# A change to a kernel

A Trainium2 kernel in raw Bass. Each change is traced through the code before it is run; then its result is given, and at the end why.

## The inputs

From the reference program:

~~~python
kernel_name = 'mk_macaron_d1_jaxref_r8_0ead74'
~~~

The reference program's inputs, by name, type and shape:

~~~text
L0_attn_x: float32 [32, 256, 128]
L0_attn_W_in: float32 [772, 128]
L0_attn_conv_w: float32 [512, 4]
L0_attn_conv_b: float32 [512]
L0_attn_dt_bias: float32 [4]
L0_attn_A_log: float32 [4]
L0_attn_Dskip: float32 [4]
L0_attn_norm_w: float32 [256]
L0_attn_W_out: float32 [128, 256]
L0_attn_ln_g: float32 [128]
L0_attn_ln_b: float32 [128]
L0_ffn_Wr: float32 [128, 8]
L0_ffn_br: float32 [8]
L0_ffn_W1: float32 [8, 128, 256]
L0_ffn_b1: float32 [8, 256]
L0_ffn_W2: float32 [8, 256, 128]
L0_ffn_b2: float32 [8, 128]
~~~

## The kernel

This version passes the check below. Parts that the changes do not touch are left out, as marked.

~~~python
from contextlib import ExitStack
import concourse.bass as bass
from concourse import mybir
ALU = mybir.AluOpType
ACT = mybir.ActivationFunctionType
AX = mybir.AxisListType
F32 = mybir.dt.float32
BF16 = mybir.dt.bfloat16
I32 = mybir.dt.int32
ENGINE = mybir.EngineType
P = 128
D = 128
D_INNER = 256
NHEADS = 4
HEADDIM = D_INNER // NHEADS
NSTATE = 128
D_CONV = 4
NEXP = 8
FF = 256
EPS = 1e-5
SEQ = 256
CH = SEQ // P
BW = 4
TW = BW * CH
ROWS_BOUND = (2 * TW * P + NEXP * (P - 1)) // P
GROUP = 4
IN_FLIGHT = 3
RING = GROUP * IN_FLIGHT
NB = -(-ROWS_BOUND // RING) * RING
GROUPS = NB // GROUP
ROUNDS = NB // RING
ZCOL, XCOL, DTCOL = 0, D_INNER, 2 * D_INNER + 2 * NSTATE
NPROJ = DTCOL + NHEADS
MAGIC = 0x5F3759DF
HUGE = 3.0e38
class Chain:
    def __init__(self, eng, sem, base):
        self.eng, self.sem, self.base, self.k = eng, sem, base, 0
# ... lines 39 to 41 left out
    def settle(self):
        self.eng.wait_ge(self.sem, self.base + self.k)
    def link(self, ins):
        self.mark(ins)
        yield
        self.settle()
def advance(side, pieces=1):
    for _ in range(pieces):
        next(side, None)
def finish(side):
    for _ in side:
        pass
RSQRT_STEPS = 12
DISPATCH_STEPS = 2 * TW + 1 + RSQRT_STEPS + 30
MIX0_STEPS = 3 * TW + 2 * RSQRT_STEPS + 17
SCAN_STEPS = 2 * BW + 1 + RSQRT_STEPS
COMBINE_STEPS = TW
def build_program(nc, x, w_in_t, conv_w, conv_b, dt_bias, a_log, dskip, norm_w, w_out_t,
                  ln_g, ln_b, wr, br, w1, b1, w2, b2, out):
    n_seq = x.shape[0]
    NT = n_seq * SEQ // P
    NW = NT // TW
# ... lines 64 to 66 left out
    sorted_in = [nc.dram_tensor(f"sorted_in{p}", [NB * P, D], F32, kind="Internal").ap() for p in range(2)]
    sorted_out = [nc.dram_tensor(f"sorted_out{p}", [NB * P, D], F32, kind="Internal").ap() for p in range(2)]
    cs_dram = nc.dram_tensor("cs_rows", [CH * BW * NHEADS, P], F32, kind="Internal").ap()
    with ExitStack() as ctx:
        def sb(name, shape, dt=F32):
            return ctx.enter_context(nc.sbuf_tensor(name, shape, dt))
        def sem(name):
            return ctx.enter_context(nc.semaphore(name))
        ident = sb("ident", [P, P])
        upper = sb("upper", [P, P])
        below_bf = sb("below_bf", [P, P], BF16)
        ones = sb("ones", [P, P])
        ones_bf = sb("ones_bf", [P, P], BF16)
        causal = sb("causal", [P, 3, P])
# ... lines 81 to 86 left out
        w_out_sb = sb("w_out_sb", [P, 2, D])
        conv_w_sb = sb("conv_w_sb", [P, 4, D_CONV])
        conv_b_sb = sb("conv_b_sb", [P, 4])
        dtb_sb = sb("dtb_sb", [P, NHEADS])
# ... lines 91 to 100 left out
        X = sb("X", [P, NT, D])
# ... lines 102 to 152 left out
        cs_t = sb("cs_t", [P, CH * BW * NHEADS])
        ncs_t = sb("ncs_t", [P, CH, BW, NHEADS])
        cs_r = sb("cs_r", [CH * BW * NHEADS, P])
        csb = sb("csb", [P, CH, BW * NHEADS, P])
        acc = sb("acc", [P, 2, 2 * SEQ])
        xbc = sb("xbc", [P, 4, BW * SEQ])
        zs = sb("zs", [P, 2, BW * SEQ])
        xdt = sb("xdt", [P, 2, CH, NHEADS, HEADDIM])
        gm = sb("gm", [P, 2, 3, P])
        decay = sb("decay", [P, 2, 3 * NHEADS * P])
        yz = sb("yz", [P, 2, 2, SEQ])
        sq = sb("sq", [P, 2, SEQ])
        ss = sb("ss", [P, 2, SEQ])
        o_sb = sb("o_sb", [P, BW, 2 * D + 2 * 64])
        bank = [ctx.enter_context(nc.psum_tensor(f"bank{i}", [P, 512], F32)) for i in range(8)]
        def per_pass(name):
            return [sem(f"{name}_pass{p}") for p in range(2)]
        def per_group(name):
            return [[sem(f"{name}_pass{p}_group{s}") for s in range(IN_FLIGHT)] for p in range(2)]
        weights_loaded = sem("weights_loaded")
        pool_consts = sem("pool_consts")
        pool_fill = sem("pool_fill")
        sorted_zeroed = sem("sorted_zeroed")
        fixed_dve = sem("fixed_dve")
# ... lines 177 to 227 left out
        p_zs = sem("p_zs")
        b_chain = sem("b_chain")
        b_T = sem("b_T")
        b_G = sem("b_G")
        b_xdt = sem("b_xdt")
        b_gm = sem("b_gm")
        b_decay = sem("b_decay")
        b_mix = sem("b_mix")
        b_Y = sem("b_Y")
        b_yz = sem("b_yz")
        b_sq = sem("b_sq")
        b_ss = sem("b_ss")
        b_O = sem("b_O")
        b_o = sem("b_o")
        b_x = sem("b_x")
        WEIGHT_DMAS = 17
        POOL_CONSTS = 10
        def consts_ready(eng):
            eng.wait_ge(weights_loaded, 16 * WEIGHT_DMAS)
            eng.wait_ge(pool_consts, POOL_CONSTS)
            eng.wait_ge(fixed_dve, 3)
            eng.wait_ge(fixed_act, 1)
        def step_past(eng, marker):
            eng.sem_inc(marker, 1)
# ... lines 252 to 254 left out
        def decay_view(s):
            first = s[:, 0:NHEADS * SEQ].rearrange("p (h l) -> p h l", h=NHEADS)
            second = s[:, NHEADS * SEQ:].rearrange("p (h l) -> p h l", h=NHEADS)
            return first, second
        FIRST, LOOP_FROM, LOOP_TO, LAST = -2, 2, NW - 2, NW + 1
        def has(v):
            return not isinstance(v, int) or 0 <= v < NW
        def count(v):
            return min(max(v, 0), NW) if isinstance(v, int) else v
        def wait_past(eng, semaphore, value):
            if not isinstance(value, int) or value > 0:
                eng.wait_ge(semaphore, value)
        def run_steps(eng, step):
            for k in range(FIRST, LOOP_FROM):
                step(k)
            with eng.Fori(LOOP_FROM, LOOP_TO) as k:
                step(k)
            for k in range(LOOP_TO, LAST + 1):
                step(k)
        block = ctx.enter_context(nc.Block())
        @block.sync
        def _(sp):
# ... lines 277 to 326 left out
            def experts(v, p, next_v):
                wait_sp(gathered[p], 256 * v)
                coming = experts_of(p, IN_FLIGHT)
                for g in range(GROUPS):
                    ahead = g + IN_FLIGHT
                    if ahead == GROUPS and next_v is not None:
                        sources_ready(next_v, 1 - p)
                        coming = experts_of(1 - p, 0)
                    store(v, p, g)
                    if ahead < GROUPS:
                        load(p, ahead, coming)
                        if ahead + 1 < GROUPS:
                            coming = experts_of(p, ahead + 1)
                    elif next_v is not None:
                        load(1 - p, ahead - GROUPS, coming)
                        if ahead + 1 < GROUPS + IN_FLIGHT:
                            coming = experts_of(1 - p, ahead + 1 - GROUPS)
            def step(k):
                if has(k + 1):
                    if not has(k - 2):
                        first_loads(k + 1, 0)
                    experts(k + 1, 0, None)
                if has(k - 2):
                    wait_sp(c_x[1], TW * (k - 1))
                    sp.dma_start(out_rows[:, bass.ds((k - 2) * TW, TW), :],
                                 X[:, bass.ds((k - 2) * TW, TW), :]).then_inc(out_stored, 16)
                if has(k + 3) and not (isinstance(k, int) and k < 0):
                    load_x(k + 3)
                if has(k - 1):
                    first_loads(k - 1, 1)
                    experts(k - 1, 1, k + 2 if has(k + 2) else None)
            for k in range(FIRST, LOOP_FROM):
                step(k)
# ... lines 360 to 365 left out
        def _(pool):
            pool.memset(wr_pad[:], 0.0).then_inc(pool_fill, 1)
            pool.memset(yg[:], 0.0).then_inc(pool_fill, 1)
            pool.memset(ident[:], 0.0).then_inc(pool_consts, 1)
            pool.memset(ones[:], 1.0).then_inc(pool_consts, 1)
            pool.memset(ones_bf[:], 1.0).then_inc(pool_consts, 1)
            pool.memset(causal[:, 1, :], 1.0).then_inc(pool_consts, 1)
            pool.wait_ge(pool_consts, 4)
            pool.affine_select(out=ident[:], in_=ident[:], compare_op=ALU.not_equal, fill=1.0, base=0,
                               pattern=[[-1, P]], channel_multiplier=1).then_inc(pool_consts, 1)
            for dst in (upper[:], causal[:, 0, :], causal[:, 2, :]):
                pool.affine_select(out=dst, in_=ones[:], compare_op=ALU.is_ge, fill=0.0, base=0,
                                   pattern=[[1, P]], channel_multiplier=-1).then_inc(pool_consts, 1)
            pool.affine_select(out=below_bf[:], in_=ones_bf[:], compare_op=ALU.is_ge, fill=0.0, base=-1,
                               pattern=[[1, P]], channel_multiplier=-1).then_inc(pool_consts, 1)
            def numbers(dst, parts, base, pattern, n):
                if n:
                    pool.wait_ge(pool_fill, 2 + 2 * n)
                pool.iota(itmp[0:parts, 0:dst.free_size()], pattern=pattern, base=base,
                          channel_multiplier=0).then_inc(pool_fill, 1)
                pool.wait_ge(pool_fill, 3 + 2 * n)
                pool.tensor_copy(dst, itmp[0:parts, 0:dst.free_size()]).then_inc(pool_fill, 1)
            numbers(expert_rev[:].rearrange("p i e -> p (i e)"), P, NEXP, [[0, TW], [-1, NEXP]], 0)
            numbers(tile_start[:].rearrange("p e j -> p (e j)"), P, 0, [[0, NEXP], [P, TW]], 1)
            numbers(block_no[:].rearrange("p k e -> p (k e)"), 1, 0, [[1, NB], [0, NEXP]], 2)
            pool.memset(not_first[:], 1.0).then_inc(pool_fill, 1)
            pool.wait_ge(pool_fill, 9)
            pool.memset(not_first[:, :, 0:1], 0.0).then_inc(pool_consts, 1)
            pool.wait_ge(sorted_zeroed, 16 * 2 * -(-NB // (2 * TW)))
            def scatter(v, p):
                pool.wait_ge(d_plan[p], v + 1)
                wait_past(pool, e_T[p], v * NB)
                step_past(pool, pool_past)
                for k in range(2):
                    for i in range(TW):
                        pool.indirect_dma_start(
                            out=sorted_in[p], out_offset=bass.IndirectOffsetOnAxis(ap=idx[:, p, k, i:i + 1], axis=0),
                            in_=xn[:, p, i, :], in_offset=None).then_inc(scattered[p], 16)
            def gather(v, p, other):
                for s in range(IN_FLIGHT):
                    pool.wait_ge(y_stored[p][s], 16 * ROUNDS * (v + 1))
                wait_past(pool, c_x[p], TW * v)
                wait_past(pool, c_x[1 - p], TW * count(other))
                step_past(pool, pool_past)
                for k in range(2):
                    for i in range(TW):
                        pool.indirect_dma_start(
                            out=yg[:, k, i, :], out_offset=None, in_=sorted_out[p],
                            in_offset=bass.IndirectOffsetOnAxis(ap=idx[:, p, k, i:i + 1], axis=0)).then_inc(gathered[p], 16)
            def step(k):
                if has(k - 2):
                    gather(k - 2, 1, k + 1)
                if has(k + 1):
                    gather(k + 1, 0, k - 1)
                if has(k - 1):
                    scatter(k - 1, 1)
                if has(k + 2):
                    scatter(k + 2, 0)
            run_steps(pool, step)
        @block.scalar
        def _(act):
            act.wait_ge(weights_loaded, 16 * WEIGHT_DMAS)
            act.activation(aneg_sb[:], aneg_sb[:], ACT.Exp).then_inc(fixed_act, 1)
            consts_ready(act)
            def route(v, p):
                for half in range(2):
                    act.wait_ge(d_T[p], 2 * v + half + 1)
                    act.activation(xnT[:, 512 * half:512 * half + 512], bank[6][:], ACT.Copy).then_inc(d_xT[p], 1)
                    yield
                act.wait_ge(d_margin[p], v + 1)
                act.activation(ex[:], dm[:], ACT.Exp).then_inc(d_exp[p], 1)
            def prepare(v):
                for half in range(2):
                    act.wait_ge(m_T, 2 * v + half + 1)
                    act.activation(unT[:, 512 * half:512 * half + 512], bank[6][:], ACT.Identity,
                                   bias=lnb_sb[:], scale=lng_sb[:]).then_inc(m_uT, 1)
                    yield
                act.wait_ge(m_abs, v + 1)
                act.activation(dte[:], dta[:], ACT.Exp, scale=-1.0).then_inc(m_exp, 1)
                yield
                act.wait_ge(m_one, v + 1)
                act.activation(dtl[:], dtu[:], ACT.Ln).then_inc(m_log, 1)
                yield
                act.wait_ge(m_csT, v + 1)
                wait_past(act, cs_loaded, 16 * v)
                act.activation(cs_r[:], bank[7][0:CH * BW * NHEADS, 0:P], ACT.Copy).then_inc(m_csr, 1)
                act.wait_ge(m_csr, v + 1)
                act.dma_start(cs_dram, cs_r[:]).then_inc(cs_stored, 16)
                yield
                act.wait_ge(cs_stored, 16 * (v + 1))
                act.dma_start(csb[:].rearrange("p c k l -> p (c k l)"),
                              cs_dram.rearrange("r l -> (r l)").partition_broadcast(P)).then_inc(cs_loaded, 16)
            def experts(v, p, done, side, at):
                for q in range(2):
                    wait_past(act, e_Y[q], NB * done[q])
                def take_x(b):
                    act.wait_ge(e_T[p], v * NB + b + 1)
                    if b >= 2:
                        act.wait_ge(e_H[p], v * NB + b - 1)
                    act.activation(xbT[:, b % 2, :], bank[b % 2][:, 0:P], ACT.Copy).then_inc(e_xT[p], 1)
                def hidden(b):
                    act.wait_ge(e_H[p], v * NB + b + 1)
                    if b >= 2:
                        act.wait_ge(e_Y[p], v * NB + b - 1)
                    for f in range(2):
                        ins = act.activation(hb[:, b % 2, f, :], bank[2 + b % 2][:, P * f:P * f + P], ACT.Relu,
                                             bias=w1b[:, b % RING, FF + f:FF + f + 1])
                    ins.then_inc(e_h[p], 1)
                take_x(0)
                for b in range(NB):
                    if b + 1 < NB:
                        take_x(b + 1)
                    hidden(b)
                    advance(side, at.count(b))
                finish(side)
            def project(w):
                def silu(k):
# ... lines 483 to 485 left out
                for q in range(2):
                    for i in range(4):
# ... lines 488 to 491 left out
                        act.activation(acc[:, k % 2, :], bank[k % 4][:], ACT.Identity, bias=conv_b_sb[:, i:i + 1],
                                       scale=conv_w_sb[:, i, D_CONV - 1:D_CONV]).then_inc(p_acc, 1)
                        if k >= 1:
                            silu(k - 1)
# ... lines 496 to 500 left out
            def mixer(w, side):
                def decays(j):
                    if j == 0:
                        act.wait_ge(cs_loaded, 16 * (w + 1))
                    wait_past(act, b_Y, BW * w + j - 1)
                    first, second = decay_view(decay[:, j % 2, :])
                    for h in range(NHEADS):
                        act.activation(first[:, h, :].rearrange("p (c l) -> p c l", c=CH),
                                       csb[:, :, j * NHEADS + h, :], ACT.Exp,
                                       bias=ncs_t[:, 0, j, h:h + 1]).then_inc(b_decay, 1)
                    for h in range(NHEADS):
                        act.activation(second[:, h, :], csb[:, 1, j * NHEADS + h, :], ACT.Exp,
                                       bias=ncs_t[:, 1, j, h:h + 1]).then_inc(b_decay, 1)
                def square(j):
                    act.wait_ge(b_yz, BW * w + j + 1)
                    wait_past(act, b_ss, BW * w + j)
                    act.activation(sq[:], yz[:, j % 2], ACT.Square).then_inc(b_sq, 1)
                def take_out(j):
                    act.wait_ge(b_O, BW * w + j + 1)
                    act.activation(o_sb[:, j, :], bank[4 + j % 2][:, 0:2 * D + 2 * 64], ACT.Copy).then_inc(b_o, 1)
                project(w)
                advance(side)
                decays(0)
                advance(side)
                wait_past(act, b_x, TW * w)
                for j in range(BW):
                    if j + 1 < BW:
                        decays(j + 1)
                    square(j)
                    if j >= 1:
                        take_out(j - 1)
                    if j == 1:
                        advance(side)
                take_out(BW - 1)
                finish(side)
            def step(k):
                side = route(k - 1, 1) if has(k - 1) else iter(())
                if has(k + 1):
                    experts(k + 1, 0, (count(k + 1), count(k - 1)), side, ROUTE_AT)
                finish(side)
                side = route(k + 2, 0) if has(k + 2) else iter(())
                if has(k):
                    mixer(k, side)
                finish(side)
                side = prepare(k + 1) if has(k + 1) else iter(())
                if has(k - 1):
                    experts(k - 1, 1, (count(k + 2), count(k - 1)), side, PREPARE_AT)
                finish(side)
            ROUTE_AT = (8, 9, 15)
            PREPARE_AT = (14, 16, 17, 18, 22)
            run_steps(act, step)
        @block.tensor
        def _(pe):
            consts_ready(pe)
            def small_banks_free(plans0, plans1, prepared):
                wait_past(pe, d_plan[0], count(plans0))
                wait_past(pe, d_plan[1], count(plans1))
                wait_past(pe, m_chain, count(prepared) * MIX0_STEPS)
                wait_past(pe, m_csr, count(prepared))
            def route(v, p, used):
                small_banks_free(*used)
                for half in range(2):
                    if half == 1:
                        pe.wait_ge(d_xT[p], 2 * v + 1)
                    pe.wait_ge(d_xn[p], TW * v + 4 * half + 4)
                    for i in range(4):
                        mm = pe.transpose(bank[6][:, P * i:P * i + P], xn[:, p, 4 * half + i, :], ident[:])
                    mm.then_inc(d_T[p], 1)
                    yield
                for half in range(2):
                    pe.wait_ge(d_xT[p], 2 * v + half + 1)
                    for i in range(4 * half, 4 * half + 4):
                        mm = pe.matmul(bank[7][:, 64 * i:64 * i + 64], xnT[:, P * i:P * i + P], wr_pad[:],
                                       start=True, stop=True)
                mm.then_inc(d_logits[p], 1)
                yield
                pe.wait_ge(d_chosen[p], v + 1)
                by_expert = chosen[:].rearrange("p i e -> p e i")
                pe.matmul(bank[6][:, 0:64], below_bf[:], by_expert, start=True, stop=True)
                pe.matmul(bank[6][:, 64:128], ones_bf[:], by_expert, start=True, stop=True).then_inc(d_rank[p], 1)
            def prepare(v, used):
                small_banks_free(*used)
                for half in range(2):
                    pe.wait_ge(m_u, TW * v + 4 * half + 4)
                    if half == 1:
                        pe.wait_ge(m_uT, 2 * v + 1)
                    for i in range(4):
                        mm = pe.transpose(bank[6][:, P * i:P * i + P], un[:, 4 * half + i, :], ident[:])
                    mm.then_inc(m_T, 1)
                    yield
                pe.wait_ge(m_uT, 2 * v + 2)
                for i in range(TW):
                    mm = pe.matmul(bank[7][:, 64 * i:64 * i + 64], unT[:, P * i:P * i + P],
                                   w_in_sb[:, NPROJ - 64:NPROJ], start=True, stop=True)
                mm.then_inc(m_dt, 1)
                yield
                pe.wait_ge(m_a, v + 1)
                half = BW * NHEADS
                a_rows = a_t[:].rearrange("p c j h -> p (c j h)")
                pe.matmul(bank[6][:, 0:2 * half], upper[:], a_rows, start=True, stop=False)
                pe.matmul(bank[6][:, half:2 * half], ones[:], a_rows[:, 0:half], start=False,
                          stop=True).then_inc(m_cs, 1)
                yield
                pe.wait_ge(m_cst, v + 1)
                pe.transpose(bank[7][0:2 * half, 0:P], cs_t[:], ident[:]).then_inc(m_csT, 1)
# ... lines 606 to 609 left out
            def experts(v, p, done, side, at):
                banks_free(done)
                pe.wait_ge(d_plan[p], v + 1)
                def turn_x(b):
                    if b % GROUP == 0:
                        pe.wait_ge(xb_loaded[p][b % RING // GROUP], 16 * (ROUNDS * v + b // RING + 1))
                    if b >= 2:
                        pe.wait_ge(e_xT[p], v * NB + b - 1)
                    pe.transpose(bank[b % 2][:, 0:P], xb[:, b % RING, :], ident[:]).then_inc(e_T[p], 1)
                def up(b):
                    if b % GROUP == 0:
                        pe.wait_ge(w1_loaded[p][b % RING // GROUP], 16 * GROUP * (ROUNDS * v + b // RING + 1))
                    pe.wait_ge(e_xT[p], v * NB + b + 1)
                    if b >= 2:
                        pe.wait_ge(e_h[p], v * NB + b - 1)
                    for f in range(2):
                        mm = pe.matmul(bank[2 + b % 2][:, P * f:P * f + P], w1b[:, b % RING, P * f:P * f + P],
                                       xbT[:, b % 2, :], start=True, stop=True)
                        if f == 0:
                            numbers[b % 2] = expert_of(ENGINE.PE, p, b)
                    mm.then_inc(e_H[p], 1)
                def down(b):
                    e = numbers[b % 2]
                    pe.wait_ge(e_h[p], v * NB + b + 1)
                    if b >= 2:
                        pe.wait_ge(e_y[p], v * NB + b - 1)
                    for f in range(2):
                        mm = pe.matmul(bank[4 + b % 2][:, 0:P], hb[:, b % 2, f, :],
                                       w2_sb[:, bass.ds(2 * e + f, 1), :].rearrange("p a d -> p (a d)"),
                                       start=(f == 0), stop=(f == 1))
                    mm.then_inc(e_Y[p], 1)
                numbers = [None, None]
                turn_x(0)
                turn_x(1)
                up(0)
                for b in range(NB):
                    if b + 2 < NB:
                        turn_x(b + 2)
                    if b >= 1:
                        down(b - 1)
                    if b + 1 < NB:
                        up(b + 1)
                    advance(side, at.count(b))
                down(NB - 1)
                finish(side)
            def mixer(w, done, side):
                banks_free(done)
                for q in range(2):
                    for i in range(4):
# ... lines 659 to 661 left out
                        pe.matmul(bank[k % 4][:], w_in_sb[:, XCOL + P * i:XCOL + P * i + P],
                                  unT[:, 512 * q:512 * q + 512], start=True, stop=True).then_inc(p_xbc, 1)
                    for m in range(2):
                        if q == 1:
                            pe.wait_ge(p_zs, 4 * w + m + 1)
                        pe.matmul(bank[4 + m][:], w_in_sb[:, ZCOL + P * m:ZCOL + P * m + P],
                                  unT[:, 512 * q:512 * q + 512], start=True, stop=True).then_inc(p_z, 1)
                def sources(j):
                    wait_past(pe, b_xdt, BW * w + j)
                    for c in range(CH):
                        for m in range(2):
                            t = SEQ * j + P * c
                            mm = pe.transpose(bank[0][:, 256 * c + P * m:256 * c + P * m + P],
                                              xbc[:, m, t:t + P], ident[:])
                    mm.then_inc(b_T, 1)
                    wait_past(pe, b_gm, BW * w + j)
                    t = SEQ * j
                    pe.matmul(bank[1][:, 0:SEQ], xbc[:, 2, t:t + P], xbc[:, 3, t:t + SEQ], start=True, stop=True)
                    pe.matmul(bank[1][:, SEQ:SEQ + P], xbc[:, 2, t + P:t + SEQ], xbc[:, 3, t + P:t + SEQ],
                              start=True, stop=True).then_inc(b_G, 1)
                def outputs(j):
                    pe.wait_ge(b_mix, 2 * (BW * w + j + 1))
                    wait_past(pe, b_yz, BW * w + j - 1)
                    first, second = decay_view(decay[:, j % 2, :])
                    for h in range(NHEADS):
                        a = HEADDIM * (h % 2)
                        o = bank[2 + j % 2][a:a + HEADDIM, SEQ * (h // 2):SEQ * (h // 2) + SEQ]
                        pe.matmul(o, xdt[:, j % 2, 0, h, :], first[:, h, :], start=True, stop=False)
                        mm = pe.matmul(o[:, P:SEQ], xdt[:, j % 2, 1, h, :], second[:, h, :], start=False, stop=True)
                    mm.then_inc(b_Y, 1)
                def project_out(j):
                    pe.wait_ge(b_ss, BW * w + j + 1)
                    wait_past(pe, b_o, BW * w + j - 1)
                    o = bank[4 + j % 2]
                    for c in range(CH):
                        for m in range(2):
                            pe.matmul(o[:, D * c:D * c + D], yz[:, j % 2, m, P * c:P * c + P], w_out_sb[:, m, :],
                                      start=(m == 0), stop=(m == 1))
                        mm = pe.matmul(o[:, 2 * D + 64 * c:2 * D + 64 * c + 64], ss[:, j % 2, P * c:P * c + P],
                                       ones[:, 0:64], start=True, stop=True)
                    mm.then_inc(b_O, 1)
                advance(side)
                pe.wait_ge(p_silu, 8 * (w + 1))
                pe.wait_ge(p_tap, 8 * (w + 1))
                sources(0)
                advance(side)
                sources(1)
                advance(side)
                outputs(0)
                for j in range(BW):
                    if j + 2 < BW:
                        sources(j + 2)
                    if j + 1 < BW:
                        outputs(j + 1)
                    project_out(j)
                    if j == 1:
                        advance(side)
                finish(side)
            def step(k):
                side = route(k - 1, 1, (k + 2, k - 1, k + 1)) if has(k - 1) else iter(())
                if has(k + 1):
                    experts(k + 1, 0, (count(k + 1), count(k - 1), count(k)), side, ROUTE_AT)
                finish(side)
                side = route(k + 2, 0, (k + 2, k, k + 1)) if has(k + 2) else iter(())
                if has(k):
                    mixer(k, (count(k + 2), count(k - 1), count(k)), side)
                finish(side)
                side = prepare(k + 1, (k + 3, k, k + 1)) if has(k + 1) else iter(())
                if has(k - 1):
                    experts(k - 1, 1, (count(k + 2), count(k - 1), count(k + 1)), side, PREPARE_AT)
                finish(side)
            ROUTE_AT = (8, 9, 10, 15)
            PREPARE_AT = (14, 16, 17, 20, 22)
            run_steps(pe, step)
        @block.vector
        def _(dve):
            dve.wait_ge(weights_loaded, 16 * WEIGHT_DMAS)
            dve.wait_ge(fixed_act, 1)
            dve.tensor_scalar(aneg_sb[:], aneg_sb[:], -1.0, None, ALU.mult).then_inc(fixed_dve, 1)
            for m in range(2):
                dve.tensor_scalar(w_out_sb[:, m, :], w_out_sb[:, m, :], normw_sb[:, m:m + 1], None,
                                  ALU.mult).then_inc(fixed_dve, 1)
            consts_ready(dve)
            def rsqrt(ch, bufs):
# ... lines 746 to 760 left out
                    ch.mark(dve.bn_stats(stats[:, i, :], x_tile(v, i)))
                    yield
                ch.settle()
                step_past(dve, dve_past)
                for i in range(TW):
                    ch.mark(dve.bn_aggr(mv[:, i, :], stats[:, i, :]))
                    yield
                ch.settle()
                yield from ch.link(dve.tensor_scalar(rs_v[:], mv[:, :, 1], EPS, None, ALU.add))
            def over_experts(a):
                return a.unsqueeze(2).broadcast_to([P, TW, NEXP])
            def route(v, p, between):
                if p == 0:
                    dve.wait_ge(x_loaded, 16 * (v + 1))
                    step_past(dve, dve_past)
                ch = Chain(dve, d_chain[p], v * DISPATCH_STEPS)
                yield from moments(ch, v)
                yield from rsqrt(ch, rs)
                y = rs_y[:].bitcast(F32)
                wait_past(dve, scattered[p], 256 * v)
                for i in range(TW):
                    dve.tensor_scalar(xn[:, p, i, :], x_tile(v, i), mv[:, i, 0:1], y[:, i:i + 1],
                                      ALU.subtract, ALU.mult).then_inc(d_xn[p], 1)
                    yield
                dve.wait_ge(d_logits[p], v + 1)
                logits = bank[7][:].rearrange("p (i e) -> p i e", i=TW)[:, :, 0:NEXP]
                yield from ch.link(dve.tensor_tensor(lg[:], logits, br_sb[:].unsqueeze(1).broadcast_to([P, TW, NEXP]),
                                                     ALU.add))
                src = lg
                for k in range(2):
                    yield from ch.link(dve.tensor_reduce(mx[:, 2 * k, :], src[:], AX.X, ALU.max))
                    yield from ch.link(dve.tensor_tensor(sc[:], src[:], over_experts(mx[:, 2 * k, :]), ALU.is_equal))
                    yield from ch.link(dve.tensor_tensor(sc[:], sc[:], expert_rev[:], ALU.mult))
                    yield from ch.link(dve.tensor_reduce(mx[:, 2 * k + 1, :], sc[:], AX.X, ALU.max))
                    yield from ch.link(dve.tensor_tensor(oh[:, k], expert_rev[:], over_experts(mx[:, 2 * k + 1, :]),
                                                         ALU.is_equal))
                    if k == 0:
                        yield from ch.link(dve.scalar_tensor_tensor(lg2[:], oh[:, 0], -HUGE, lg[:], ALU.mult, ALU.add))
                        src = lg2
                dve.tensor_tensor(chosen[:], oh[:, 0], oh[:, 1], ALU.add).then_inc(d_chosen[p], 1)
                dve.tensor_tensor(dm[:], mx[:, 2, :], mx[:, 0, :], ALU.subtract).then_inc(d_margin[p], 1)
                yield
                yield from between
                dve.wait_ge(d_exp[p], v + 1)
                yield from ch.link(dve.tensor_scalar(rs_t[:], ex[:], 2.0, 2.0, ALU.mult, ALU.add))
                yield from ch.link(dve.reciprocal(gate[:, p, 0, :], rs_t[:]))
                ch.mark(dve.tensor_tensor(gate[:, p, 1, :], gate[:, p, 0, :], ex[:], ALU.mult))
                yield
                dve.wait_ge(d_rank[p], v + 1)
                before = bank[6][:, 0:64].rearrange("p (e i) -> p e i", e=NEXP)
                total = bank[6][:, 64:128].rearrange("p (e i) -> p e i", e=NEXP)
                yield from ch.link(dve.tensor_tensor_scan(incl[:].rearrange("p e i -> p (e i)"),
                                                          not_first[:].rearrange("p e i -> p (e i)"),
                                                          bank[6][:, 64:128], 0.0, ALU.mult, ALU.add))
# ... lines 815 to 818 left out
                yield from ch.link(dve.tensor_reduce(nblk[:], cmp[:], AX.X, ALU.add))
                yield from ch.link(dve.tensor_tensor_scan(bend[:], ones[:, 0:NEXP], nblk[:], 0.0, ALU.mult, ALU.add))
                yield from ch.link(dve.tensor_tensor(bstart[:], bend[:], nblk[:], ALU.subtract))
                yield from ch.link(dve.scalar_tensor_tensor(rank[:], bstart[:].unsqueeze(2).broadcast_to([P, NEXP, TW]),
# ... lines 823 to 835 left out
                step_past(dve, dve_past)
            def combine(v, p):
                ch = Chain(dve, c_chain[p], v * COMBINE_STEPS)
                dve.wait_ge(gathered[p], 256 * (v + 1))
                for i in range(TW):
                    ch.mark(dve.scalar_tensor_tensor(x_tile(v, i), yg[:, 0, i, :], gate[:, p, 0, i:i + 1],
                                                     x_tile(v, i), ALU.mult, ALU.add))
                    yield
                ch.settle()
                for i in range(TW):
                    dve.scalar_tensor_tensor(x_tile(v, i), yg[:, 1, i, :], gate[:, p, 1, i:i + 1],
                                             x_tile(v, i), ALU.mult, ALU.add).then_inc(c_x[p], 1)
                    yield
                dve.wait_ge(c_x[p], TW * (v + 1))
                step_past(dve, dve_past)
                assert ch.k == COMBINE_STEPS
            def prepare(v):
                ch = Chain(dve, m_chain, v * MIX0_STEPS)
                step_past(dve, dve_past)
# ... lines 855 to 905 left out
            def experts(v, p, done, side, rate):
                def rows(b):
                    e = numbers[b % 2]
                    dve.wait_ge(e_Y[p], v * NB + b + 1)
                    s = b % RING
                    if b % GROUP == 0 and b >= RING:
                        dve.wait_ge(y_stored[p][s // GROUP], 16 * (ROUNDS * v + b // RING))
                    elif b % GROUP == 0:
                        for q in range(2):
                            wait_past(dve, y_stored[q][s // GROUP], 16 * ROUNDS * done[q])
                    dve.tensor_tensor(yb[:, s, :].unsqueeze(1), bank[4 + b % 2][:, 0:P].unsqueeze(1),
                                      b2_sb[:, bass.ds(e, 1), :], ALU.add).then_inc(e_y[p], 1)
                dve.wait_ge(d_plan[p], v + 1)
                step_past(dve, dve_past)
                numbers = [expert_of(ENGINE.DVE, p, 0), None]
                for b in range(NB):
                    rows(b)
                    if b + 1 < NB:
                        numbers[(b + 1) % 2] = expert_of(ENGINE.DVE, p, b + 1)
                    advance(side, rate[b])
                finish(side)
            def mixer(w, side):
                for q in range(2):
                    for i in range(4):
                        k = 4 * q + i
                        dve.wait_ge(p_acc, 8 * w + k + 1)
                        a = acc[:, k % 2, :].rearrange("p (j t) -> p j t", j=2)
                        v = bank[k % 4][:].rearrange("p (j t) -> p j t", j=2)
                        for back in range(1, D_CONV):
                            if back > 1:
                                dve.wait_ge(p_older, 16 * w + 2 * k + back - 1)
                            ins = dve.scalar_tensor_tensor(
                                a[:, :, back:], v[:, :, :SEQ - back], conv_w_sb[:, i, D_CONV - 1 - back:D_CONV - back],
                                a[:, :, back:], ALU.mult, ALU.add)
                            ins.then_inc(p_older if back < D_CONV - 1 else p_tap, 1)
                            if k > 0:
                                advance(side, 2 if back < D_CONV - 1 else 1)
                def weights(j):
                    dve.wait_ge(b_T, BW * w + j + 1)
                    wait_past(dve, b_Y, BW * w + j - 1)
                    dve.tensor_tensor(xdt[:, j % 2], bank[0][:].rearrange("p (c h d) -> p c h d", c=CH, h=NHEADS),
                                      dt_t[:, :, j, :].unsqueeze(3).broadcast_to([P, CH, NHEADS, HEADDIM]),
                                      ALU.mult).then_inc(b_xdt, 1)
                    dve.wait_ge(b_G, BW * w + j + 1)
                    dve.tensor_tensor(gm[:, j % 2].rearrange("p a l -> p (a l)"), bank[1][:, 0:3 * P],
                                      causal[:].rearrange("p a l -> p (a l)"), ALU.mult).then_inc(b_gm, 1)
                    advance(side, 2)
                    dve.wait_ge(b_gm, BW * w + j + 1)
                    dve.wait_ge(b_decay, 8 * (BW * w + j + 1))
                    mixing = decay_view(decay[:, j % 2, :])
                    g = gm[:, j % 2].rearrange("p a l -> p (a l)")
                    for part, cols in ((0, slice(0, SEQ)), (1, slice(SEQ, 3 * P))):
                        n = cols.stop - cols.start
                        dve.scalar_tensor_tensor(mixing[part], mixing[part], 1.0,
                                                 g[:, cols].unsqueeze(1).broadcast_to([P, NHEADS, n]),
                                                 ALU.min, ALU.mult).then_inc(b_mix, 1)
                    advance(side, 4 if j >= 2 else 0)
                def gated(j):
                    dve.wait_ge(b_Y, BW * w + j + 1)
                    wait_past(dve, b_O, BW * w + j - 1)
                    for m in range(2):
                        t = slice(SEQ * j, SEQ * j + SEQ)
                        ch.mark(dve.scalar_tensor_tensor(yz[:, j % 2, m, :], xbc[:, m, t], dskip_sb[:, m:m + 1],
                                                         bank[2 + j % 2][:, SEQ * m:SEQ * m + SEQ], ALU.mult, ALU.add))
                    advance(side, 2)
                    ch.settle()
                    dve.tensor_tensor(yz[:, j % 2], yz[:, j % 2], zs[:, :, SEQ * j:SEQ * j + SEQ],
                                      ALU.mult).then_inc(b_yz, 1)
                    advance(side, 2)
                def squares(j):
                    dve.wait_ge(b_sq, BW * w + j + 1)
                    dve.tensor_tensor(ss[:, j % 2, :], sq[:, 0, :], sq[:, 1, :],
                                      ALU.add).then_inc(b_ss, 1)
                    advance(side, 2)
                def last_norm():
                    dve.wait_ge(b_o, BW * (w + 1))
                    sums = o_sb[:, :, 2 * D:].rearrange("p j (c e) -> p j c e", c=CH)[:, :, :, 0]
                    yield from ch.link(dve.tensor_scalar(fin_v[:].rearrange("p (j c) -> p j c", j=BW), sums,
                                                         1.0 / D_INNER, EPS, ALU.mult, ALU.add))
                    yield from rsqrt(ch, fin)
                    y = fin_y[:].bitcast(F32)
                    for i in range(TW):
                        dve.scalar_tensor_tensor(x_tile(w, i), o_sb[:, i // CH, D * (i % CH):D * (i % CH) + D],
                                                 y[:, i:i + 1], x_tile(w, i), ALU.mult, ALU.add).then_inc(b_x, 1)
                    dve.wait_ge(b_x, TW * (w + 1))
                    step_past(dve, dve_past)
                ch = Chain(dve, b_chain, w * SCAN_STEPS)
                dve.wait_ge(p_zs, 4 * (w + 1))
                weights(0)
                for j in range(BW):
                    if j + 1 < BW:
                        weights(j + 1)
                    gated(j)
                    squares(j)
                for _ in last_norm():
                    advance(side)
                assert ch.k == SCAN_STEPS, ch.k
                finish(side)
            def step(k):
                idle = iter(range(2 * TW))
                late = combine(k - 2, 1) if has(k - 2) else idle
                side = route(k - 1, 1, late) if has(k - 1) else late
                if has(k + 1):
                    experts(k + 1, 0, (count(k + 1), count(k - 1)), side, ROUTE_RATE)
                finish(side)
                idle = iter(range(2 * TW))
                late = combine(k + 1, 0) if has(k + 1) else idle
                side = route(k + 2, 0, late) if has(k + 2) else late
                if has(k):
                    mixer(k, side)
                finish(side)
                side = prepare(k + 1) if has(k + 1) else iter(())
                if has(k - 1):
                    experts(k - 1, 1, (count(k + 2), count(k - 1)), side, PREPARE_RATE)
                finish(side)
            ROUTE_RATE = [5] * 7 + [2, 0, 0, 0] + [4] * (NB - 11)
            PREPARE_RATE = [4] * NB
            run_steps(dve, step)
def kernel(**inputs):
    import numpy as np
    import concourse.bacc as bacc
    from concourse.bass_utils import run_bass_kernel_spmd
    def col(v, m):
        v = np.asarray(v)
        return np.ascontiguousarray(np.moveaxis(v.reshape(m, P, *v.shape[1:]), 0, 1))
    a = {k.removeprefix("L0_"): np.asarray(v) for k, v in inputs.items()}
    arrays = {
        "x": a["attn_x"], "w_in_t": np.ascontiguousarray(a["attn_W_in"].T),
# ... lines 1034 to 1042 left out
    args = {n: nc.dram_tensor(f"in_{n}", v.shape, mybir.dt.from_np(v.dtype), kind="ExternalInput").ap()
            for n, v in arrays.items()}
    out = nc.dram_tensor("out", a["attn_x"].shape, F32, kind="ExternalOutput").ap()
# ... lines 1046 to 1049 left out
~~~

## The check

Each version is built for the chip and then run in the instruction-level simulator with its race detector on. The run must end, and the outputs must be finite and agree with the reference within bounds. A version can fail by a data race, a semaphore race, a deadlock, NaN or inf, wrong values, a read of memory that it has not written, or a refusal by the build. The simulator fills memory that was never written with NaN and refuses most reads of bytes that still belong to an earlier tile. The race detector takes semaphore waits and drains, with what follows from them, as order. Queue order serves between TensorE's matmuls and transposes, except in the row-tile case below; on another engine it does not order a compute instruction's write after an earlier compute instruction's read, whatever the distance. It also counts as data races, when nothing orders them, two engines on one PSUM bank and 32-partition quadrant, reads included; two matmuls from different row tiles of one tiling mode into one bank and quadrant; and two Pool instructions in which different Q7 cores both read or both write the same 16 partitions, the cores being counted from each operand's start partition. A wait on an engine's compute instruction covers its earlier compute instructions. Most reads of SBUF or PSUM bytes last written under another tensor's name are refused, padding included.

## Change 1, to the kernel above

~~~diff
--- before.py
+++ after.py
@@ -1,4 +1,5 @@
 from contextlib import ExitStack
+from itertools import chain
 import concourse.bass as bass
 from concourse import mybir
 ALU = mybir.AluOpType
@@ -161,8 +162,7 @@
         gm = sb("gm", [P, 2, 3, P])
         decay = sb("decay", [P, 2, 3 * NHEADS * P])
         yz = sb("yz", [P, 2, 2, SEQ])
-        sq = sb("sq", [P, 2, SEQ])
-        ss = sb("ss", [P, 2, SEQ])
+        sq = sb("sq", [P, 2, 2, SEQ])
         o_sb = sb("o_sb", [P, BW, 2 * D + 2 * 64])
         bank = [ctx.enter_context(nc.psum_tensor(f"bank{i}", [P, 512], F32)) for i in range(8)]
         def per_pass(name):
@@ -236,7 +236,6 @@
         b_Y = sem("b_Y")
         b_yz = sem("b_yz")
         b_sq = sem("b_sq")
-        b_ss = sem("b_ss")
         b_O = sem("b_O")
         b_o = sem("b_o")
         b_x = sem("b_x")
@@ -434,6 +433,7 @@
                     yield
                 act.wait_ge(d_margin[p], v + 1)
                 act.activation(ex[:], dm[:], ACT.Exp).then_inc(d_exp[p], 1)
+                yield
             def prepare(v):
                 for half in range(2):
                     act.wait_ge(m_T, 2 * v + half + 1)
@@ -513,15 +513,13 @@
                                        bias=ncs_t[:, 1, j, h:h + 1]).then_inc(b_decay, 1)
                 def square(j):
                     act.wait_ge(b_yz, BW * w + j + 1)
-                    wait_past(act, b_ss, BW * w + j)
-                    act.activation(sq[:], yz[:, j % 2], ACT.Square).then_inc(b_sq, 1)
+                    wait_past(act, b_O, BW * w + j - 1)
+                    act.activation(sq[:, j % 2], yz[:, j % 2], ACT.Square).then_inc(b_sq, 1)
                 def take_out(j):
                     act.wait_ge(b_O, BW * w + j + 1)
                     act.activation(o_sb[:, j, :], bank[4 + j % 2][:, 0:2 * D + 2 * 64], ACT.Copy).then_inc(b_o, 1)
                 project(w)
-                advance(side)
                 decays(0)
-                advance(side)
                 wait_past(act, b_x, TW * w)
                 for j in range(BW):
                     if j + 1 < BW:
@@ -529,25 +527,24 @@
                     square(j)
                     if j >= 1:
                         take_out(j - 1)
-                    if j == 1:
-                        advance(side)
+                advance(side)
                 take_out(BW - 1)
-                finish(side)
+                advance(side)
             def step(k):
                 side = route(k - 1, 1) if has(k - 1) else iter(())
                 if has(k + 1):
                     experts(k + 1, 0, (count(k + 1), count(k - 1)), side, ROUTE_AT)
                 finish(side)
-                side = route(k + 2, 0) if has(k + 2) else iter(())
+                side = route(k + 2, 0) if has(k + 2) else iter(range(3))
                 if has(k):
                     mixer(k, side)
-                finish(side)
-                side = prepare(k + 1) if has(k + 1) else iter(())
+                if has(k + 1):
+                    side = chain(side, prepare(k + 1))
                 if has(k - 1):
                     experts(k - 1, 1, (count(k + 2), count(k - 1)), side, PREPARE_AT)
                 finish(side)
             ROUTE_AT = (8, 9, 15)
-            PREPARE_AT = (14, 16, 17, 18, 22)
+            PREPARE_AT = (4, 17, 19, 20, 21, 23)
             run_steps(act, step)
         @block.tensor
         def _(pe):
@@ -578,6 +575,7 @@
                 by_expert = chosen[:].rearrange("p i e -> p e i")
                 pe.matmul(bank[6][:, 0:64], below_bf[:], by_expert, start=True, stop=True)
                 pe.matmul(bank[6][:, 64:128], ones_bf[:], by_expert, start=True, stop=True).then_inc(d_rank[p], 1)
+                yield
             def prepare(v, used):
                 small_banks_free(*used)
                 for half in range(2):
@@ -690,23 +688,21 @@
                         mm = pe.matmul(o[:, P:SEQ], xdt[:, j % 2, 1, h, :], second[:, h, :], start=False, stop=True)
                     mm.then_inc(b_Y, 1)
                 def project_out(j):
-                    pe.wait_ge(b_ss, BW * w + j + 1)
+                    pe.wait_ge(b_sq, BW * w + j + 1)
                     wait_past(pe, b_o, BW * w + j - 1)
                     o = bank[4 + j % 2]
                     for c in range(CH):
                         for m in range(2):
                             pe.matmul(o[:, D * c:D * c + D], yz[:, j % 2, m, P * c:P * c + P], w_out_sb[:, m, :],
                                       start=(m == 0), stop=(m == 1))
-                        mm = pe.matmul(o[:, 2 * D + 64 * c:2 * D + 64 * c + 64], ss[:, j % 2, P * c:P * c + P],
-                                       ones[:, 0:64], start=True, stop=True)
+                        for m in range(2):
+                            mm = pe.matmul(o[:, 2 * D + 64 * c:2 * D + 64 * c + 64], sq[:, j % 2, m, P * c:P * c + P],
+                                           ones[:, 0:64], start=(m == 0), stop=(m == 1))
                     mm.then_inc(b_O, 1)
-                advance(side)
                 pe.wait_ge(p_silu, 8 * (w + 1))
                 pe.wait_ge(p_tap, 8 * (w + 1))
                 sources(0)
-                advance(side)
                 sources(1)
-                advance(side)
                 outputs(0)
                 for j in range(BW):
                     if j + 2 < BW:
@@ -714,24 +710,24 @@
                     if j + 1 < BW:
                         outputs(j + 1)
                     project_out(j)
-                    if j == 1:
+                    if j >= BW - 2:
                         advance(side)
-                finish(side)
+                advance(side)
             def step(k):
                 side = route(k - 1, 1, (k + 2, k - 1, k + 1)) if has(k - 1) else iter(())
                 if has(k + 1):
                     experts(k + 1, 0, (count(k + 1), count(k - 1), count(k)), side, ROUTE_AT)
                 finish(side)
-                side = route(k + 2, 0, (k + 2, k, k + 1)) if has(k + 2) else iter(())
+                side = route(k + 2, 0, (k + 2, k, k + 1)) if has(k + 2) else iter(range(4))
                 if has(k):
                     mixer(k, (count(k + 2), count(k - 1), count(k)), side)
-                finish(side)
-                side = prepare(k + 1, (k + 3, k, k + 1)) if has(k + 1) else iter(())
+                if has(k + 1):
+                    side = chain(side, prepare(k + 1, (k + 3, k, k + 1)))
                 if has(k - 1):
                     experts(k - 1, 1, (count(k + 2), count(k - 1), count(k + 1)), side, PREPARE_AT)
                 finish(side)
             ROUTE_AT = (8, 9, 10, 15)
-            PREPARE_AT = (14, 16, 17, 20, 22)
+            PREPARE_AT = (4, 17, 19, 20, 22, 23)
             run_steps(pe, step)
         @block.vector
         def _(dve):
@@ -769,7 +765,7 @@
                 yield from ch.link(dve.tensor_scalar(rs_v[:], mv[:, :, 1], EPS, None, ALU.add))
             def over_experts(a):
                 return a.unsqueeze(2).broadcast_to([P, TW, NEXP])
-            def route(v, p, between):
+            def route(v, p, early, late):
                 if p == 0:
                     dve.wait_ge(x_loaded, 16 * (v + 1))
                     step_past(dve, dve_past)
@@ -782,6 +778,7 @@
                     dve.tensor_scalar(xn[:, p, i, :], x_tile(v, i), mv[:, i, 0:1], y[:, i:i + 1],
                                       ALU.subtract, ALU.mult).then_inc(d_xn[p], 1)
                     yield
+                yield from early
                 dve.wait_ge(d_logits[p], v + 1)
                 logits = bank[7][:].rearrange("p (i e) -> p i e", i=TW)[:, :, 0:NEXP]
                 yield from ch.link(dve.tensor_tensor(lg[:], logits, br_sb[:].unsqueeze(1).broadcast_to([P, TW, NEXP]),
@@ -800,7 +797,7 @@
                 dve.tensor_tensor(chosen[:], oh[:, 0], oh[:, 1], ALU.add).then_inc(d_chosen[p], 1)
                 dve.tensor_tensor(dm[:], mx[:, 2, :], mx[:, 0, :], ALU.subtract).then_inc(d_margin[p], 1)
                 yield
-                yield from between
+                yield from late
                 dve.wait_ge(d_exp[p], v + 1)
                 yield from ch.link(dve.tensor_scalar(rs_t[:], ex[:], 2.0, 2.0, ALU.mult, ALU.add))
                 yield from ch.link(dve.reciprocal(gate[:, p, 0, :], rs_t[:]))
@@ -938,8 +935,6 @@
                                 a[:, :, back:], v[:, :, :SEQ - back], conv_w_sb[:, i, D_CONV - 1 - back:D_CONV - back],
                                 a[:, :, back:], ALU.mult, ALU.add)
                             ins.then_inc(p_older if back < D_CONV - 1 else p_tap, 1)
-                            if k > 0:
-                                advance(side, 2 if back < D_CONV - 1 else 1)
                 def weights(j):
                     dve.wait_ge(b_T, BW * w + j + 1)
                     wait_past(dve, b_Y, BW * w + j - 1)
@@ -959,7 +954,7 @@
                         dve.scalar_tensor_tensor(mixing[part], mixing[part], 1.0,
                                                  g[:, cols].unsqueeze(1).broadcast_to([P, NHEADS, n]),
                                                  ALU.min, ALU.mult).then_inc(b_mix, 1)
-                    advance(side, 4 if j >= 2 else 0)
+                    advance(side, 4)
                 def gated(j):
                     dve.wait_ge(b_Y, BW * w + j + 1)
                     wait_past(dve, b_O, BW * w + j - 1)
@@ -971,11 +966,6 @@
                     ch.settle()
                     dve.tensor_tensor(yz[:, j % 2], yz[:, j % 2], zs[:, :, SEQ * j:SEQ * j + SEQ],
                                       ALU.mult).then_inc(b_yz, 1)
-                    advance(side, 2)
-                def squares(j):
-                    dve.wait_ge(b_sq, BW * w + j + 1)
-                    dve.tensor_tensor(ss[:, j % 2, :], sq[:, 0, :], sq[:, 1, :],
-                                      ALU.add).then_inc(b_ss, 1)
                     advance(side, 2)
                 def last_norm():
                     dve.wait_ge(b_o, BW * (w + 1))
@@ -996,30 +986,30 @@
                     if j + 1 < BW:
                         weights(j + 1)
                     gated(j)
-                    squares(j)
                 for _ in last_norm():
                     advance(side)
                 assert ch.k == SCAN_STEPS, ch.k
-                finish(side)
             def step(k):
                 idle = iter(range(2 * TW))
-                late = combine(k - 2, 1) if has(k - 2) else idle
-                side = route(k - 1, 1, late) if has(k - 1) else late
+                nothing = iter(())
+                other = combine(k - 2, 1) if has(k - 2) else idle
+                side = route(k - 1, 1, nothing, other) if has(k - 1) else other
                 if has(k + 1):
                     experts(k + 1, 0, (count(k + 1), count(k - 1)), side, ROUTE_RATE)
                 finish(side)
                 idle = iter(range(2 * TW))
-                late = combine(k + 1, 0) if has(k + 1) else idle
-                side = route(k + 2, 0, late) if has(k + 2) else late
+                other = combine(k + 1, 0) if has(k + 1) else idle
+                side = route(k + 2, 0, other, nothing) if has(k + 2) else chain(other, iter(range(ROUTE_PIECES)))
                 if has(k):
                     mixer(k, side)
-                finish(side)
-                side = prepare(k + 1) if has(k + 1) else iter(())
+                if has(k + 1):
+                    side = chain(side, prepare(k + 1))
                 if has(k - 1):
                     experts(k - 1, 1, (count(k + 2), count(k - 1)), side, PREPARE_RATE)
                 finish(side)
+            ROUTE_PIECES = 69
             ROUTE_RATE = [5] * 7 + [2, 0, 0, 0] + [4] * (NB - 11)
-            PREPARE_RATE = [4] * NB
+            PREPARE_RATE = [5] * NB
             run_steps(dve, step)
 def kernel(**inputs):
     import numpy as np
~~~

### Trace

1. The diff in order:
   - `chain` is imported.
   - `sq` becomes `[P, 2, 2, SEQ]`. `ss` and `b_ss` go.
   - ACT `route` gains a last `yield`. `square(j)` writes `sq[:, j % 2]` behind `b_O`. The ACT mixer keeps two `advance(side)` calls, and its side is chained with `prepare`. `PREPARE_AT` is new.
   - PE `route` gains a last `yield`. `project_out` waits `b_sq` and sums the two `sq` halves in bank 4/5. Its mixer advances three times. The side is chained and `PREPARE_AT` is new.
   - DVE `route` takes `early, late`. The advances under the conv taps go, and `weights` always advances 4. `squares` and the mixer's `finish` go. The side is chained, with `ROUTE_PIECES = 69` and `PREPARE_RATE` 5.

2. Space and names. `sq` grows by 2 KiB per partition and `ss` frees 2 KiB, so the net is zero. No printed line reads `ss` or `b_ss` afterwards. Each `sq` half is written whole by `square(j)` before `project_out(j)` passes `b_sq >= BW*w + j + 1`.

3. Could `square(j)` overwrite `sq` while PE reads it? For w=0, j=2, slot 0: `wait_past(act, b_O, BW * w + j - 1)` asks 1, which `project_out(0)` posts. For j=3 it asks 2. For w=1, j=0 it asks 3, which is `project_out(2)` of w=0 and the last reader of slot 0. For j=1 it asks 4. Each slot is free before its write, and the same wait orders ACT's write after its own earlier write to that slot.

4. Does `yz` lose a guard with DVE's `b_sq` wait? `gated(2)` waits `b_O >= BW*w + 1`. That increment follows `project_out(0)`, which passed `b_sq` for j=0, so both the ACT read and the PE reads of `yz[:, 0]` are over. PE also used to learn of `b_yz` through `b_ss`. Now it does so through `b_sq`, since `square` waits `b_yz`.

5. Accumulation in bank 4/5. The order is columns 0:128 (m=0 start, m=1 stop), then 256:320 (start, stop), then c=1. Per the Trainium skill's PSUM page a start clears the bits of the whole bank but not its data. Every earlier group has ended by then, and m=1 follows its own m=0 directly. The sum over K=128 of both halves equals the old sum of `ss`. `take_out` reads after `b_O`, and `project_out(j)` waits `b_o` for j-2.

6. Do old bank releases depend on `squares`? The next writers of banks 2 and 3 can learn of DVE's reads through `b_yz`, and of banks 4 and 5 through `b_o`. `take_out(3)` follows `square(3)`, which waited for the last `b_yz`. The body of `banks_free` is left out, but nothing in it names `b_ss`, since the semaphore's removal did not touch it.

7. DVE pieces of `route(k+2, 0)`. Moments give 17, rsqrt 12 and `xn` 8, which makes 37. The early combine gives 16, so 53. The `lg` link is piece 54, eleven links reach 65, and `chosen`/`dm` is 66. `d_exp` is awaited in 67 and `d_rank` in 70. The remaining links end at about 84 or 85. Mixer advances: four `weights` of 6, four `gated` of 4 and 13 in `last_norm` make 53. Combine therefore ends exactly with the mixer.

8. Can the mixer lock up? PE piece 1 comes after `project_out(2)` and needs 4 `xn` tiles, piece 33. DVE reaches 34 in `gated(2)` before its `b_yz`. PE piece 2, after `project_out(3)`, needs piece 37 and `d_xT` 2v+1. DVE reaches 38 before the last `b_yz`, and ACT copies before `take_out(3)`. ACT piece 2 waits PE piece 2, and PE piece 3 waits ACT piece 2: a line, with no cycle. Combine at piece 38 waits `gathered[0]`, which rests on the finished `experts(k+1, 0)` and an earlier combine.

9. Can `experts(k-1, 1)` lock up on the rest of route? DVE does 54–58 after `rows(0)`, 59–63 after `rows(1)` and 64–68 after `rows(2)`. PE at b=4 wants `d_chosen`, piece 66. It has issued `down(3)`, which needs only `rows(1)`, and `rows(2)` needs `down(2)`. ACT at b=4 wants `d_margin`, also piece 66. DVE piece 67 wants ACT's `d_exp` after `hidden(4)`, which needs `up(4)` and `down(2)`. Piece 70, after `rows(3)`, wants `d_rank`, issued by PE at b=4. All are reachable.

10. Shared small buffers. PE `prepare(k+1, (k+3, k, k+1))` waits `d_plan[0]` to k+3, so banks 6 and 7 stay with route until DVE has ended it. `gate[:, 0]` is rewritten after combine has consumed it, and `idx` after combine has waited `gathered[0]`. On SP, `sources_ready` for the next pass comes at g=3, while DVE ends route around `rows(6)`. Row 20 needs only the store of g=2.

11. Prepare schedule. PE at b=17 has issued `down(16)`, so DVE may have 17·5 = 85 pieces in this pass, about 53 or 54 of them prepare's. Counting 85 pieces ahead of prepare's, at 19 it is 63, at 20 it is 68, at 22 it is 78 and at 23 it is 83. The old limits for the two `m_u` halves were 56 and 64. The place of `m_u` in DVE `prepare` is left out, so the first half has about three pieces less room and this cannot be counted. ACT's `m_abs` and `m_one` at 20 and 21 get 73 and 78 against the old 72 and 76. `m_a` and `m_cst` get 78 and 83 against 80 and 88.

12. Edges. For k=NW-2, PE uses `range(4)` and ACT `range(3)`, matching route's pieces with their new last yields, and DVE has 16+69 = 85. For k=-1 there is neither mixer nor pass 1, so `finish(side)` runs route, then `prepare(0)`, in the same order everywhere. For k=0, PE, ACT and DVE finish after the mixer. Each step ends with its side exhausted, so the `Fori` bodies close.

13. Forecast. No printed line leaves an access unordered. The riskiest new access is ACT's write of `sq[:, j % 2]`, closed by `wait_past(act, b_O, BW * w + j - 1)`. The remaining risk is a deadlock at PE's first prepare piece at b=17, which rests on lines left out. The exact fit of the other counts speaks for a pass.

Verdict before the run: it passes the check (chance of passing: 72 in 100).

### Result

The version passed the check.

## Why change 1 passed

A near version deadlocked:

~~~text
DeadlockException: Deadlock detected!
simulate(): machine quiescent with 7 timeline(s) still parked — deadlock:
  Core 0: PE waits for DVE, DVE waits for PE.
  The program has branches, so an instruction said to be still to come may never run.
  Core 0: PE is stuck at I-22385 (FusedRegOps, just before kernel.py:635): e_y_pass1 (Sem161) is 133 and must be >= 134. DVE I-20547 (TensorTensor, kernel.py:913) would add 1, but comes 3 instructions after I-20544, where DVE is stuck; 58 more instructions would add to it.
[cut]
~~~

From that version to this one:

~~~diff
--- before.py
+++ after.py
@@ -1000,5 +1000,5 @@
                 idle = iter(range(2 * TW))
                 other = combine(k + 1, 0) if has(k + 1) else idle
-                side = route(k + 2, 0, other, nothing) if has(k + 2) else other
+                side = route(k + 2, 0, other, nothing) if has(k + 2) else chain(other, iter(range(ROUTE_PIECES)))
                 if has(k):
                     mixer(k, side)
@@ -1008,4 +1008,5 @@
                     experts(k - 1, 1, (count(k + 2), count(k - 1)), side, PREPARE_RATE)
                 finish(side)
+            ROUTE_PIECES = 69
             ROUTE_RATE = [5] * 7 + [2, 0, 0, 0] + [4] * (NB - 11)
             PREPARE_RATE = [5] * NB
~~~

The rule is from the code: DVE must not reach a `prepare` wait on PE before the row adds that PE needs to get there. `NB` is 24. The message's `134` is `down(15)` at v=5, waiting for `rows(13)`, while 133 means that `rows(12)` is done. With `I-20547` as `rows(13)`, the 58 further increments leave 10 rows of v=5 and 48 for v=6 and 7, so `NW` is 8 and this is k=6, where `has(k + 2)` is false.

In the near version the side there was only `other`, 16 pieces, used up within the mixer's 53. `prepare` then ran 5 pieces per row from `rows(0)`, so after `rows(12)` DVE was somewhere in pieces 61 to 65, likely waiting for `m_dt` (its wait is in left-out lines). PE, stuck in `down(15)` at loop b=16, issues `prepare` pieces at 17, 19 and 20.

`chain(other, iter(range(ROUTE_PIECES)))` restores 16+69 = 85 pieces, leaving 32 fillers after the mixer. The same stop then falls after `rows(18)` or `rows(19)`, and PE reaches b=20 through `down(19)`, which needs only `rows(17)`. The new `sq` slots are kept by `wait_past(act, b_O, BW * w + j - 1)`.

On a chip. No chip run of this version is shown, and a pass in the simulator leaves that open.

The trace in hindsight. Steps 8, 9 and 12 decided it; step 12 names the line that matters, "DVE has 16+69 = 85", and the count recomputes. Step 11 asks only whether DVE has pieces enough by each PE or ACT turn; its 53, 63, 68, 78 and 83 recompute with 85 pieces ahead of `prepare`. It does not ask the reverse, whether DVE runs ahead into a PE wait, which is how the near version stopped, so step 13 looks at the wrong side of the risk. The pass settles the doubt over the `m_u` halves for this schedule. Steps 6 and 11 rested on left-out lines (`banks_free`, DVE `prepare`), and step 7 used the length of `rsqrt`, partly left out.

To carry over. When side work of one phase is chained into the next across engines, count the pieces in the edge steps where a phase is absent: fillers must keep each engine from reaching a cross-engine wait too early as well as too late.
